# A change to a kernel

A Trainium2 kernel in raw Bass. Each change is traced through the code before it is run; then its result is given, and at the end why.

## The inputs

The reference program's inputs, by name, type and shape:

~~~text
L0_attn_x: float32 [2, 1024, 128]
L0_attn_Wq: float32 [512, 128]
L0_attn_Wk: float32 [512, 128]
L0_attn_Wv: float32 [1024, 128]
L0_attn_Wa: float32 [1024, 128]
L0_attn_ba: float32 [1024]
L0_attn_Wb: float32 [8, 128]
L0_attn_bb: float32 [8]
L0_attn_Wg: float32 [1024, 128]
L0_attn_Wo: float32 [128, 1024]
L0_attn_qc_w: float32 [512, 1, 4]
L0_attn_qc_b: float32 [512]
L0_attn_kc_w: float32 [512, 1, 4]
L0_attn_kc_b: float32 [512]
L0_attn_vc_w: float32 [1024, 1, 4]
L0_attn_vc_b: float32 [1024]
L0_attn_ln_w: float32 [128]
L0_attn_ln_b: float32 [128]
L0_ffn_router_w: float32 [8, 128]
L0_ffn_w1: float32 [128, 1536]
L0_ffn_w2: float32 [1536, 128]
L1_attn_w_kv_down: float32 [128, 128]
L1_attn_w_kv_up: float32 [128, 2048]
L1_attn_w_q: float32 [128, 1024]
L1_attn_w_out: float32 [1024, 128]
L1_ffn_W_router: float32 [128, 8]
L1_ffn_b_router: float32 [8]
L1_ffn_W1: float32 [8, 128, 512]
L1_ffn_b1: float32 [8, 512]
L1_ffn_W2: float32 [8, 512, 128]
L1_ffn_b2: float32 [8, 128]
~~~

## The kernel

This version passes the check below. Parts that the changes do not touch are left out, as marked.

~~~python
from contextlib import ExitStack
import concourse.bass as bass
from concourse import mybir
F32 = mybir.dt.float32
BF16 = mybir.dt.bfloat16
I32, U32 = mybir.dt.int32, mybir.dt.uint32
ALU = mybir.AluOpType
ACT = mybir.ActivationFunctionType
AX = mybir.AxisListType
P = 128
B, T, C = 2, 1024, 128
NT = B * T // P
H, DK, DV, TAPS = 8, 64, 128, 4
G = H * DK // P
# ... lines 15 to 17 left out
NC = TS // CH
BK = 4
NB = CH // BK
# ... lines 21 to 26 left out
        self.order = self.items(slots)
# ... lines 28 to 37 left out
    def kept(self, count):
        f, n = divmod(count, len(self.order))
        if f >= NS:
            f, n = NS - 1, count - (NS - 1) * len(self.order)
        filled = self.order * f + self.order_of(f)[:n]
        vector = filled[-1] in self.by_vector
        return vector, sum((item in self.by_vector) == vector for item in filled)
class Chain:
    def __init__(self, engine, semaphore):
        self.engine, self.semaphore, self.count = engine, semaphore, 0
    def step(self, instruction):
        self.count += 1
        instruction.then_inc(self.semaphore, 1)
        self.engine.wait_ge(self.semaphore, self.count)
def stage_end(nc, sems):
    numbers = sorted(s.num for s in sems)
    first = [n for n in numbers if n - 1 not in numbers]
    last = [n for n in numbers if n + 1 not in numbers]
    for lo, hi in zip(first, last):
        nc.gpsimd.sem_clear(range(lo, hi + 1))
    nc.all_engine_barrier()
def make_constants(nc, pool, made, cst):
    ch = Chain(pool, made)
    select = nc.gpsimd.affine_select
    for name, value in (("ident", 1.0), ("centre", 1.0 / P - 1.0)):
        fill = 0.0 if name == "ident" else 1.0 / P
        ch.step(nc.gpsimd.memset(cst[name][:, :], value))
        ch.step(select(out=cst[name][:, :], in_=cst[name][:, :], pattern=[[-1, P]], compare_op=ALU.is_equal,
                       fill=fill, base=0, channel_multiplier=1))
# ... lines 67 to 75 left out
    for part in range(2):
# ... lines 77 to 93 left out
        ch.step(select(out=v, in_=v, pattern=[[-2 * BK, G]], compare_op=ALU.is_ge, fill=0.0, base=0,
                       channel_multiplier=1))
        ch.step(select(out=v, in_=v, pattern=[[2 * BK, G]], compare_op=ALU.is_ge, fill=0.0, base=2 * BK - 1,
                       channel_multiplier=-1))
    ch.step(nc.gpsimd.memset(cst["above_diag"][:, :], 0.0))
    ch.step(select(out=cst["above_diag"][:, :], in_=cst["above_diag"][:, :], pattern=[[-1, P]],
                   compare_op=ALU.is_ge, fill=-1e30, base=0, channel_multiplier=1))
    ch.step(nc.gpsimd.memset(cst["lower"][:, :, :], 1.0))
    ch.step(select(out=cst["lower"][:, :, :], in_=cst["lower"][:, :, :], pattern=[[1, NE], [-1, NE]],
                   compare_op=ALU.is_gt, fill=0.0, base=0, channel_multiplier=0))
    ch.step(nc.gpsimd.memset(cst["ident16"][:, :], 1.0))
    ch.step(select(out=cst["ident16"][:, :], in_=cst["ident16"][:, :], pattern=[[-1, P]],
                   compare_op=ALU.is_equal, fill=0.0, base=0, channel_multiplier=1))
def delta_attention(nc, cst, ps, d, res):
    with ExitStack() as ctx:
        def sb(name, shape, dt=F32):
            return ctx.enter_context(nc.sbuf_tensor(name, shape, dt))
# ... lines 111 to 115 left out
        N = B * TS
        HALF = 4 * N
        PAD = LOOK + 1
        xT = sb("xT", [P, B, PAD + T])
# ... lines 120 to 158 left out
                def _(pool):
                    nc.gpsimd.memset(xT[:, :, 0:PAD], 0.0)
                    nc.gpsimd.memset(res[:, 0, :], 0.0)
                    make_constants(nc, pool, cst_made, cst)
                    nc.gpsimd.memset(mt[:, :, :, :, :], 0.0)
# ... lines 164 to 196 left out
        sq = sb("sq", [P, H * N])
# ... lines 198 to 209 left out
        S = {n: sem("a_" + n) for n in names.split()}
# ... lines 211 to 215 left out
        dve_chain, pool_chain = sem("a_dve_chain"), sem("a_pool_chain")
# ... lines 217 to 232 left out
        BANKS = (3, 6, 7)
# ... lines 234 to 390 left out
        tt, ts, stt = nc.vector.tensor_tensor, nc.vector.tensor_scalar, nc.vector.scalar_tensor_tensor
# ... lines 392 to 459 left out
        def pool_prepare(pool, ring, f, nx, part, after=None):
# ... lines 461 to 559 left out
            def _(sp):
                sp_spread_rates(sp, only_pre, 0, 0)
                sp_store_ends(sp, only_pre, 0, 0)
                sp.wait_ge(S["ends_stored"], 16)
                sp.wait_ge(load_late, 16 * 2)
            @block.scalar
            def _(act):
                for item in only_pre.order:
                    act_item(act, only_pre, 0, 0, item)
                for half in range(2):
                    act_diagonal(act, 0, 0, half)
                act.wait_ge(w_ready[0], 1)
                nc.scalar.copy(kt[:, 0, :], first_products[:, 2 * P:3 * P]).then_inc(wt_kept[0], 1)
# ... lines 573 to 629 left out
                def turn(cc, b, i):
                    pe.wait_ge(w_ready[b], NB * cc + i + 1)
                    if turned:
                        pe.wait_ge(*turned[-1])
                    pe.transpose(ps[:, 2, 0:P], w[:, b, :, :, :].rearrange("p i h s -> p (i h s)"),
                                 cst["ident"][:, :]).then_inc(wt_ready[b], 1)
                    turned.append((wt_kept[b], NB * cc + i + 1))
# ... lines 637 to 814 left out
        E = {n: sem("a_end_" + n) for n in ends_of}
        with nc.Block() as block:
            @block.tensor
            def _(pe):
# ... lines 819 to 824 left out
                of = o[:, 1, :, :, :].rearrange("p h b t -> p (h b t)")
                for k in range(2):
                    pe.matmul(ps[:, k, :], lhsT=cst["centre"][:, :], rhs=of[:, k * HALF:(k + 1) * HALF], start=True,
                              stop=True).then_inc(E["centred"], 1)
# ... lines 829 to 834 left out
                pe.wait_ge(E["squared"], 2)
# ... lines 836 to 842 left out
            def _(act):
                def norm(k, values):
                    act.wait_ge(E["scaled"], 2 * k + 2)
                    nc.scalar.activation(values, values, ACT.Identity, bias=ln_b[:, 0:1], scale=ln_w[:, 0:1]).then_inc(
                        E["normed"], 1)
                for k in range(2):
                    part = slice(k * HALF, (k + 1) * HALF)
                    act.wait_ge(E["centred"], k + 1)
                    nc.scalar.activation(sq_last[:, part], ps[:, k, :], ACT.Square).then_inc(E["squared"], 1)
                    nc.scalar.copy(cs_last[:, part], ps[:, k, :])
                act.wait_ge(E["var_done"], 1)
                nc.scalar.copy(var_rows[:, :], ps[:, 4, 0:PART]).then_inc(E["var_kept"], 1)
                norm(0, cs[:, :])
                for k in range(2):
                    act.wait_ge(E["gate_done"], k + 1)
                    nc.scalar.activation(gate_last[:, k * HALF:(k + 1) * HALF], ps[:, 2 + k, :], ACT.Tanh, scale=0.5).then_inc(
# ... lines 859 to 861 left out
            def _(pool):
                ch = Chain(pool, pool_chain)
                pool_rstd(pool, ch, both, 0)
# ... lines 865 to 875 left out
            def _(dve):
                def scale(values, factors):
                    for k in range(2):
                        part = slice(k * HALF, (k + 1) * HALF)
                        nc.vector.tensor_tensor(values[:, part], values[:, part], factors[:, part], ALU.mult).then_inc(
                            E["scaled"], 1)
# ... lines 882 to 887 left out
                def add(n):
                    dve.wait_ge(E["out_done"], n + 1)
                    tile = res[:, NS - 1 + n:NS + n, :]
                    nc.vector.tensor_tensor(tile, tile, ps[:, 6 + n, 0:C].unsqueeze(1), ALU.add)
                scale(cs, sq)
                gating(0, cs, gate)
                add(0)
                dve.wait_ge(S["rstd_in"], 16)
                scale(cs_last, sq_last)
                dve.wait_ge(E["gate_kept"], 2)
# ... lines 898 to 1168 stand in the diff
def softmax_attention(nc, ctx, cst, ps, weights, xT, yT, blank):
    HD = AH * AD
    wdown, wq, wkv = weights
    with ExitStack() as own:
        def sb(n, shape, dt=F32):
            return own.enter_context(nc.sbuf_tensor("b_" + n, shape, dt))
        def sem(n):
            return ctx.enter_context(nc.semaphore("b_" + n))
# ... lines 1177 to 1181 left out
        nmax, total, inv = sb("nmax", [P, 2, 4]), sb("total", [P, 2, 4]), sb("inv", [P, 2, 4])
# ... lines 1183 to 1189 left out
        s_done, max_done, exp_done, recip_done, spread_done, t_done, t_kept_a, t_kept_v, o_done, recip_kept, y_done = (
            sem(n) for n in ("s_done", "max_done", "exp_done", "recip_done", "spread_done", "t_done", "t_kept_a",
# ... lines 1192 to 1199 left out
        def tiles(w, long):
# ... lines 1201 to 1204 left out
        def chunks(w):
            out = []
            for long in (False, True):
                n = 2 * tiles(w, long)
                for c in range((n + 3) // 4):
                    out.append((long, 4 * c, min(4 * c + 4, n), (1, 3, 0, 2)[c] if long else 4 + c))
            return out
        CHUNKS = 5
        by_scalar = (False, True, False, True, False)
        def kept_chunk(w, c):
            count = sum(x == by_scalar[c] for x in by_scalar)
# ... lines 1216 to 1219 left out
        ROUND = [("q", 0), ("v", 0), ("q", 1), ("q", 2), ("v", 1), ("q", 3), ("k", 0), ("v", 2), ("k", 1), ("k", 2),
# ... lines 1221 to 1227 left out
        def kept_until(hp, n):
            mine = ROUND[:n]
            done = sum(p[0] == "v" for p in mine)
            return 8 * hp + len(mine) - done, 4 * hp + done
        with nc.Block() as block:
            @block.tensor
            def _(pe):
                def project(hp, bank, piece):
                    kind, m = piece
# ... lines 1237 to 1242 left out
                    else:
                        for t in range(4):
                            n = 4 * m + t
                            mm = pe.matmul(bank[:, t * P:(t + 1) * P], lhsT=latT[:, n * P:(n + 1) * P],
                                           rhs=wkv[:, HD + hp * P:HD + (hp + 1) * P], start=True, stop=True,
                                           skip_group_check=True)
# ... lines 1249 to 1451 left out
BLOCKS = TOP * NT // HALVES + NE - 1
STRETCH = NE * SLOTS + NE * P
ROW = C + 1
J = F1 // P
DOWN = F1 + J + C
def sparse_experts(nc, ctx, cst, ps, wout, yT, res, xT, weights, loads, blank, out):
    w1, w2, wr, br = weights
    GT, PARTS = 4, NT // 4
    PG, K, AHEAD = PARTS // HALVES, HALVES * BLOCKS, 8
    LOWEST = -3.0e38
    x_dram, y_dram = blank
    with ExitStack() as own:
        def sb(n, shape, dt=F32):
            return own.enter_context(nc.sbuf_tensor("s_" + n, shape, dt))
# ... lines 1466 to 1469 left out
        S = {n: ctx.enter_context(nc.semaphore("s_" + n)) for n in names}
# ... lines 1471 to 1474 left out
        before, ones = sb("before", [P, P]), sb("ones", [P, P])
        count_i, count = sb("count_i", [P, BLOCKS], I32), sb("count", [P, BLOCKS])
        small_i, region, order = sb("small_i", [P, 2, NE], I32), sb("region", [P, NE]), sb("order", [P, NE])
        place = sb("place", [P, GT, TOP, NT // GT, 1], I32)
        total, mean, var, std = (sb(n, [P, NT]) for n in ("total", "mean", "var", "std"))
        sq = sb("sq", [P, NT, C])
        score, hit, first, second = (sb(n, [P, GT, NE]) for n in ("score", "hit", "first", "second"))
        best = sb("best", [P, NT, TOP])
        where = sb("where", [P, GT])
        chosen = sb("chosen", [P, PARTS, TOP, GT, NE])
# ... lines 1485 to 1497 left out
        hT = sb("hT", [P, 2, J, P])
# ... lines 1499 to 1501 left out
        wide, square = [P, GT, C], [P, GT, NE]
        def of(x, s):
            return x[:, GT * s:GT * s + GT]
        def small(s):
            return ps[:, 1, 0:256] if s == PARTS - 1 else ps[:, 6 + s % 2, 0:256]
        def hidden(k, j):
            return ps[:, 6 + k % 2, j * P:(j + 1) * P] if j < J - 1 else ps[:, 2 + k % 2, 0:P]
# ... lines 1509 to 1512 left out
        with nc.Block() as block:
# ... lines 1514 to 1679 left out
                def squares(s):
                    act.wait_ge(S["centred"], s + 1)
                    nc.scalar.activation(of(sq, s), of(res, s), ACT.Square).then_inc(S["squared"], 1)
                def root(s):
                    act.wait_ge(S["summed"], s + 1)
                    nc.scalar.activation(of(std, s), of(var, s), ACT.Sqrt, bias=cst["eps"][:, 0:1], scale=1.0 / C).then_inc(
                        S["rooted"], 1)
                def keep_x(s):
                    act.wait_ge(S["turned"], s + 1)
                    nc.scalar.copy(xT[:, s * GT * P:(s + 1) * GT * P], ps[:, 4 + s % 2, :]).then_inc(S["xT_kept"], 1)
                    for w in range(TOP):
                        nc.scalar.copy(row[:, :, w, s, 0:C], of(res, s)).then_inc(S["row_kept"], 1)
# ... lines 1692 to 1728 left out
            def _(dve):
# ... lines 1730 to 1734 left out
                def centre(s, done):
                    ch.step(reduce(of(total, s), of(res, s), axis=AX.X, op=ALU.add))
                    ch.step(ts(of(mean, s), of(total, s), 1.0 / C, None, ALU.mult))
                    tt(of(res, s), of(res, s), of(mean, s).unsqueeze(2).to_broadcast(wide), ALU.subtract).then_inc(S[done], 1)
                def variance(s, squared, done):
                    dve.wait_ge(S[squared], s + 1)
                    reduce(of(var, s), of(sq, s), axis=AX.X, op=ALU.add).then_inc(S[done], 1)
                def scale(s, rooted, done):
                    dve.wait_ge(S[rooted], s + 1)
                    ch.step(nc.vector.reciprocal(of(std, s), of(std, s)))
                    tt(of(res, s), of(res, s), of(std, s).unsqueeze(2).to_broadcast(wide), ALU.mult).then_inc(S[done], 1)
# ... lines 1746 to 1820 left out
                def keep_y(k):
# ... lines 1822 to 1824 left out
                    tt(yb[:, k % AHEAD, :], ps[:, k % 2, 0:C], w2s[:, k % 3, F1 + J:DOWN], ALU.add).then_inc(S["y_kept"], 1)
                def share_out():
                    dve.wait_ge(S["exp_done"], 1)
# ... lines 1828 to 1834 left out
                def mix_part(s):
                    dve.wait_ge(yl_in[s], 16)
                    for w in range(TOP):
                        for n in range(GT * s, GT * s + GT):
                            last = nc.vector.scalar_tensor_tensor(out=res[:, n, :], in0=yl[:, n, w, :], scalar=share[:, w, n:n + 1],
# ... lines 1840 to 1852 left out
                dve.wait_ge(S["wr_in"], 16 * len(loads[0]))
# ... lines 1854 to 1893 left out
                        mix(n)
                keep_y(K - 1)
                finish(0, PARTS - PG)
                for s in range(PARTS - PG, PARTS):
                    mix_part(s)
                    centre(s, "out_centred")
                    if s > PARTS - PG:
                        variance(s - 1, "out_squared", "out_summed")
# ... lines 1902 to 1908 stand in the diff
        def sb(name, shape, dt=F32):
            return ctx.enter_context(nc.sbuf_tensor(name, shape, dt))
        ps = ctx.enter_context(nc.psum_tensor("ps", [P, 8, 512], F32))
        cst = {"ident": sb("ident", [P, P]), "centre": sb("centre", [P, P]), "mean_col": sb("mean_col", [P, 1]), "minus_half": sb("minus_half", [P, H]), "mean_rows": sb("mean_rows", [P, 32]),
               "head_sum": sb("head_sum", [P, 32]), "head_masks": sb("head_masks", [P, 2, P]), "eps": sb("eps", [P, 1]),
               "pair_rows": sb("pair_rows", [P, G]), "lower": sb("lower", [P, NE, NE]),
               "above_diag": sb("above_diag", [P, P], BF16),
               "ident16": sb("ident16", [P, P], BF16)}
        stream = sb("stream", [P, 1 + NT, C])
# ... lines 1918 to 1940 stand in the diff
        x_dram = nc.dram_tensor("slots_dram", (rows_sent, ROW), F32).ap()
        y_dram = nc.dram_tensor("out_rows_dram", (TOP * NT * P + rows_sent, C), F32).ap()
        softmax_attention(nc, ctx, cst, ps, (wdown, wq, wkv), xT, yT, (fill, zero, x_dram))
        w1, w2, wr = sb("f1_w1", [C, NE * F1]), sb("f1_w2", [P, NE * DOWN]), sb("f1_wr", [C, NE])
        br = sb("f1_br", [P, NE])
        route_pairs = [(wr[:, :], d["f1_wr"]), (br[:, :], d["f1_br"].partition_broadcast(P))]
        down = w2[:, :].rearrange("p (e f) -> p e f", e=NE)
        f1_pairs = [(w1[:, :].rearrange("c (e f) -> c e f", e=NE), d["f1_w1"]),
# ... lines 1949 to 1984 left out
~~~

## The check

Each version is built for the chip and then run in the instruction-level simulator with its race detector on. The run must end, and the outputs must be finite and agree with the reference within bounds. A version can fail by a data race, a semaphore race, a deadlock, NaN or inf, wrong values, a read of memory that it has not written, or a refusal by the build. The simulator fills memory that was never written with NaN and refuses most reads of bytes that still belong to an earlier tile.

## Change 1, to the kernel above

~~~diff
--- before.py
+++ after.py
@@ -898,271 +898,304 @@
                 gating(1, cs_last, gate_last)
                 add(1)
         stage_end(nc, every + list(E.values()))
-def layer_norm(nc, ctx, cst, ps, res, xT, name, loads=(), arrived=(), out=None):
-    GT = 4
-    groups = range(NT // GT)
+NE = 8
+TOP = 2
+F0_WIDTHS = [128] * 4 + [256] * 4
+def first_experts(nc, ctx, cst, ps, res, xT, weights, loads):
+    w1, w2, wr = weights
+    GT, PARTS, RING = 4, NT // 4, 4
+    LOWEST = -3.0e38
+    tiles = [w // P for w in F0_WIDTHS]
+    first = [sum(tiles[:e]) for e in range(NE + 1)]
+    total_tiles, last = first[NE], NE * PARTS - 1
+    KINDS = "VAG"
     with ExitStack() as own:
         def sb(n, shape, dt=F32):
-            return own.enter_context(nc.sbuf_tensor(f"{name}_{n}", shape, dt))
-        total, mean, var, std = (sb(n, [P, NT]) for n in ("total", "mean", "var", "std"))
-        sq = sb("sq", [P, NT, C])
-        centred, squared, summed, rooted, done, turned, stored, chain = (
-            ctx.enter_context(nc.semaphore(f"{name}_{n}")) for n in
-            ("centred", "squared", "summed", "rooted", "done", "turned", "stored", "chain"))
-        wide = [P, GT, C]
-        def of(x, g):
-            return x[:, GT * g:GT * g + GT]
+            return own.enter_context(nc.sbuf_tensor("e_" + n, shape, dt))
+        names = ("order_made wr_in w_in late_in centred0 squared0 summed0 rooted0 inverted0 done0 turned0 kept0 logits scored weighed "
+                 "centred1 squared1 summed1 rooted1 inverted1 done1 turned1 kept1 up relu_done rect_v rect_a rect_g down added "
+                 "chain pool_chain").split()
+        S = {n: ctx.enter_context(nc.semaphore("e_" + n)) for n in names}
+        order_i, order = sb("order_i", [P, NE], I32), sb("order", [P, NE])
+        total, mean, var, std = (sb(n, [P, 2, NT]) for n in ("total", "mean", "var", "std"))
+        sq = sb("sq", [P, 2, GT, C])
+        score, left, hit = sb("score", [P, GT, NE]), sb("left", [P, GT, NE]), sb("hit", [P, GT, NE])
+        chosen = sb("chosen", [P, 2, GT, NE])
+        best, where = sb("best", [P, GT]), sb("where", [P, GT])
+        comb = sb("comb", [P, NT, NE])
+        relu = sb("relu", [P, RING, 512])
+        hT = sb("hT", [P, 2, 2, 512])
+        wide, square = [P, GT, C], [P, GT, NE]
+        def of(x, s):
+            return x[:, GT * s:GT * s + GT]
+        def chunks(E):
+            s, e = divmod(E, NE)
+            return [(m, s * total_tiles + m) for m in range(first[e], first[e + 1])]
+        def until(E):
+            return E // NE * total_tiles + first[E % NE + 1]
+        def kind(M):
+            return KINDS[M % 3]
+        def kept(k, count):
+            return sum(kind(M) == k for M in range(count))
+        def rect_of(k):
+            return S["rect_" + k.lower()]
+        def place(E, m):
+            return hT[:, E % 2, m - first[E % NE], :]
         with nc.Block() as block:
             @block.sync
             def _(sp):
-                for semaphore, pairs in loads:
+                for semaphore, pairs in zip(("wr_in", "w_in", "late_in"), loads):
                     for dst, src in pairs:
-                        sp.dma_start(dst, src).then_inc(semaphore, 16)
-                for semaphore, transfers in arrived:
-                    sp.wait_ge(semaphore, 16 * transfers)
-                if out is not None:
-                    for g in groups:
-                        sp.wait_ge(done, g + 1)
-                        sp.dma_start(of(out, g), of(res, g)).then_inc(stored, 16)
-                    sp.wait_ge(stored, 16 * len(groups))
+                        sp.dma_start(dst, src).then_inc(S[semaphore], 16)
+                sp.wait_ge(S["late_in"], 16 * len(loads[2]))
+            @block.tensor
+            def _(pe):
+                def turn(s, k):
+                    pe.wait_ge(S[f"done{k}"], s + 1)
+                    if k == 0 and s:
+                        pe.wait_ge(S["kept0"], s)
+                    if k == 0 and s >= 3:
+                        pe.wait_ge(S["kept1"], s - 2)
+                    if k == 1 and s + 2 < PARTS:
+                        pe.wait_ge(S["kept0"], s + 3)
+                    if k == 1 and s:
+                        pe.wait_ge(S["kept1"], s)
+                    for t in range(GT):
+                        mm = pe.transpose(ps[:, 6, t * P:(t + 1) * P], res[:, GT * s + t, :], cst["ident"][:, :])
+                    mm.then_inc(S[f"turned{k}"], 1)
+                def logit(s):
+                    pe.wait_ge(S["kept0"], s + 1)
+                    if s == 0:
+                        pe.wait_ge(S["wr_in"], 16 * len(loads[0]))
+                    for t in range(GT):
+                        n = GT * s + t
+                        mm = pe.matmul(ps[:, 7, t * NE:(t + 1) * NE], lhsT=xT[:, n * P:(n + 1) * P], rhs=wr[:, :], start=True,
+                                       stop=True, skip_group_check=True)
+                    mm.then_inc(S["logits"], 1)
+                def up(E):
+                    s = E // NE
+                    pe.wait_ge(S["kept0"], s + 1)
+                    if E == 0:
+                        pe.wait_ge(S["w_in"], 16 * len(loads[1]))
+                    for m, M in chunks(E):
+                        if M >= 4:
+                            if kind(M - 4) == "V":
+                                pe.wait_ge(S["rect_v"], kept("V", M - 3))
+                            else:
+                                pe.wait_ge(S["relu_done"], M - 3)
+                        pe.matmul(ps[:, M % 4, :], lhsT=w1[:, m * P:(m + 1) * P], rhs=xT[:, s * 512:(s + 1) * 512], start=True,
+                                  stop=True).then_inc(S["up"], 1)
+                def down(E):
+                    e = E % NE
+                    for k in KINDS:
+                        if kept(k, until(E)):
+                            pe.wait_ge(rect_of(k), kept(k, until(E)))
+                    if E >= 2:
+                        pe.wait_ge(S["added"], GT * (E - 1))
+                    for t in range(GT):
+                        for j in range(tiles[e]):
+                            mm = pe.matmul(ps[:, 4 + E % 2, t * P:(t + 1) * P], lhsT=hT[:, E % 2, j, t * P:(t + 1) * P],
+                                           rhs=w2[:, first[e] + j, :], start=(j == 0), stop=(j == tiles[e] - 1),
+                                           skip_group_check=True)
+                    mm.then_inc(S["down"], 1)
+                turn(0, 0)
+                logit(0)
+                up(0)
+                for E in range(last + 1):
+                    s, e = divmod(E, NE)
+                    if E < last:
+                        up(E + 1)
+                    down(E)
+                    if e == 3 and s + 1 < PARTS:
+                        turn(s + 1, 0)
+                    if e == 4 and s + 1 < PARTS:
+                        logit(s + 1)
+                    if e == 6 and s:
+                        turn(s - 1, 1)
+                turn(PARTS - 1, 1)
+            @block.scalar
+            def _(act):
+                def squares(s, k):
+                    act.wait_ge(S[f"centred{k}"], s + 1)
+                    if s or k:
+                        act.wait_ge(S[f"summed{k}"], s)
+                    nc.scalar.activation(sq[:, k, :, :], of(res, s), ACT.Square).then_inc(S[f"squared{k}"], 1)
+                def root(s, k):
+                    act.wait_ge(S[f"summed{k}"], s + 1)
+                    nc.scalar.activation(of(std[:, k], s), of(var[:, k], s), ACT.Sqrt, bias=cst["eps"][:, 0:1],
+                                         scale=1.0 / C).then_inc(S[f"rooted{k}"], 1)
+                def keep_x(s, k):
+                    act.wait_ge(S[f"turned{k}"], s + 1)
+                    if k:
+                        act.wait_ge(S["down"], NE * (s + 1))
+                    nc.scalar.copy(xT[:, s * GT * P:(s + 1) * GT * P], ps[:, 6, :]).then_inc(S[f"kept{k}"], 1)
+                def sigmoid(s):
+                    act.wait_ge(S["logits"], s + 1)
+                    if s:
+                        act.wait_ge(S["weighed"], s)
+                    nc.scalar.activation(score[:, :, :], ps[:, 7, 0:GT * NE].rearrange("p (t e) -> p t e", t=GT),
+                                         ACT.Sigmoid).then_inc(S["scored"], 1)
+                def rectify(E):
+                    for m, M in chunks(E):
+                        act.wait_ge(S["up"], M + 1)
+                        if M >= RING:
+                            act.wait_ge(rect_of(kind(M - RING)), kept(kind(M - RING), M - RING + 1))
+                        nc.scalar.activation(relu[:, M % RING, :], ps[:, M % 4, :], ACT.Relu).then_inc(S["relu_done"], 1)
+                        if kind(M) == "A":
+                            act.wait_ge(S["relu_done"], M + 1)
+                            if E >= 2:
+                                act.wait_ge(S["down"], E - 1)
+                            nc.scalar.activation(place(E, m), relu[:, M % RING, :], ACT.Square).then_inc(S["rect_a"], 1)
+                squares(0, 0)
+                root(0, 0)
+                keep_x(0, 0)
+                sigmoid(0)
+                rectify(0)
+                for E in range(last + 1):
+                    s, e = divmod(E, NE)
+                    if E < last:
+                        rectify(E + 1)
+                    if s + 1 < PARTS:
+                        if e == 1:
+                            squares(s + 1, 0)
+                        if e == 2:
+                            root(s + 1, 0)
+                        if e == 4:
+                            keep_x(s + 1, 0)
+                    if s:
+                        if e == 4:
+                            squares(s - 1, 1)
+                        if e == 5:
+                            root(s - 1, 1)
+                        if e == 7:
+                            keep_x(s - 1, 1)
+                    if e == 5 and s + 1 < PARTS:
+                        sigmoid(s + 1)
+                squares(PARTS - 1, 1)
+                root(PARTS - 1, 1)
+                keep_x(PARTS - 1, 1)
+            @block.gpsimd
+            def _(pool):
+                def scale(s, k):
+                    pool.wait_ge(S[f"inverted{k}"], s + 1)
+                    nc.gpsimd.tensor_tensor(of(res, s), of(res, s), of(std[:, k], s).unsqueeze(2).to_broadcast(wide),
+                                            ALU.mult).then_inc(S[f"done{k}"], 1)
+                def rectify(E):
+                    for m, M in chunks(E):
+                        if kind(M) == "G":
+                            pool.wait_ge(S["relu_done"], M + 1)
+                            if E >= 2:
+                                pool.wait_ge(S["down"], E - 1)
+                            nc.gpsimd.tensor_tensor(place(E, m), relu[:, M % RING, :], relu[:, M % RING, :], ALU.mult).then_inc(
+                                S["rect_g"], 1)
+                ch = Chain(pool, S["pool_chain"])
+                ch.step(nc.gpsimd.iota(order_i[:, :], pattern=[[-1, NE]], base=NE, channel_multiplier=0))
+                nc.gpsimd.tensor_copy(order[:, :], order_i[:, :]).then_inc(S["order_made"], 1)
+                rectify(0)
+                for E in range(last + 1):
+                    s, e = divmod(E, NE)
+                    if E < last:
+                        rectify(E + 1)
+                    if e == 2 and s + 1 < PARTS:
+                        scale(s + 1, 0)
+                    if e == 5 and s:
+                        scale(s - 1, 1)
             @block.vector
             def _(dve):
-                ch = Chain(dve, chain)
-                for g in groups:
-                    ch.step(nc.vector.tensor_reduce(of(total, g), of(res, g), axis=AX.X, op=ALU.add))
-                    ch.step(nc.vector.tensor_scalar(of(mean, g), of(total, g), 1.0 / C, None, ALU.mult))
-                    nc.vector.tensor_tensor(of(res, g), of(res, g), of(mean, g).unsqueeze(2).to_broadcast(wide),
-                                            ALU.subtract).then_inc(centred, 1)
-                for g in groups:
-                    dve.wait_ge(squared, g + 1)
-                    nc.vector.tensor_reduce(of(var, g), of(sq, g), axis=AX.X, op=ALU.add).then_inc(summed, 1)
-                for g in groups:
-                    dve.wait_ge(rooted, g + 1)
-                    ch.step(nc.vector.reciprocal(of(std, g), of(std, g)))
-                    nc.vector.tensor_tensor(of(res, g), of(res, g), of(std, g).unsqueeze(2).to_broadcast(wide),
-                                            ALU.mult).then_inc(done, 1)
-            @block.scalar
-            def _(act):
-                for g in groups:
-                    act.wait_ge(centred, g + 1)
-                    nc.scalar.activation(of(sq, g), of(res, g), ACT.Square).then_inc(squared, 1)
-                for g in groups:
-                    act.wait_ge(summed, g + 1)
-                    nc.scalar.activation(of(std, g), of(var, g), ACT.Sqrt, bias=cst["eps"][:, 0:1], scale=1.0 / C).then_inc(
-                        rooted, 1)
-                if xT is not None:
-                    for g in groups:
-                        act.wait_ge(turned, g + 1)
-                        nc.scalar.copy(xT[:, g * GT * P:(g + 1) * GT * P], ps[:, g, :])
-            @block.tensor
-            def _(pe):
-                if xT is not None:
-                    for g in groups:
-                        pe.wait_ge(done, g + 1)
-                        for t in range(GT):
-                            mm = pe.transpose(ps[:, g, t * P:(t + 1) * P], res[:, GT * g + t, :], cst["ident"][:, :])
-                        mm.then_inc(turned, 1)
-NE = 8
-TOP = 2
-def route(nc, ctx, cst, ps, xT, wr, bias, comb, name):
-    with ExitStack() as own:
-        def sb(n, shape):
-            return own.enter_context(nc.sbuf_tensor(f"{name}_{n}", shape, F32))
-        score, shifted, part = sb("score", [P, NT, NE]), sb("shifted", [P, NT, NE]), sb("part", [P, NT, NE])
-        above, equal = sb("above", [P, NT, NE, NE]), sb("equal", [P, NT, NE, NE])
-        rank, total = sb("rank", [P, NT, NE]), sb("total", [P, NT])
-        logits, scored, shift_done, exp_done, chain = (ctx.enter_context(nc.semaphore(f"{name}_{n}")) for n in
-                                                       ("logits", "scored", "shift_done", "exp_done", "chain"))
-        out = ps[:, 7, 0:NT * NE].rearrange("p (n e) -> p n e", n=NT)
-        square = [P, NT, NE, NE]
-        with nc.Block() as block:
-            @block.tensor
-            def _(pe):
-                for n in range(NT):
-                    mm = pe.matmul(out[:, n, :], lhsT=xT[:, n * P:(n + 1) * P], rhs=wr[:, :], start=True, stop=True,
-                                   skip_group_check=True)
-                mm.then_inc(logits, 1)
-            @block.scalar
-            def _(act):
-                if bias is None:
-                    act.wait_ge(logits, 1)
-                    nc.scalar.activation(score[:, :, :], out, ACT.Sigmoid).then_inc(scored, 1)
-                else:
-                    act.wait_ge(shift_done, 1)
-                    nc.scalar.activation(part[:, :, :], shifted[:, :, :], ACT.Exp).then_inc(exp_done, 1)
-            @block.vector
-            def _(dve):
-                ch = Chain(dve, chain)
-                if bias is None:
-                    dve.wait_ge(scored, 1)
-                    value = score
-                else:
-                    dve.wait_ge(logits, 1)
-                    ch.step(nc.vector.tensor_tensor(score[:, :, :], out, bias[:, :].unsqueeze(1).to_broadcast([P, NT, NE]), ALU.add))
-                    ch.step(nc.vector.tensor_reduce(total[:, :], score[:, :, :], axis=AX.X, op=ALU.max))
-                    nc.vector.tensor_tensor(shifted[:, :, :], score[:, :, :], total[:, :].unsqueeze(2).to_broadcast([P, NT, NE]),
-                                            ALU.subtract).then_inc(shift_done, 1)
-                    value = part
-                other = score[:, :, :].unsqueeze(2).to_broadcast(square)
-                mine = score[:, :, :].unsqueeze(3).to_broadcast(square)
-                nc.vector.tensor_tensor(above[:, :, :, :], other, mine, ALU.is_gt)
-                ch.step(nc.vector.tensor_tensor(equal[:, :, :, :], other, mine, ALU.is_equal))
-                ch.step(nc.vector.tensor_tensor(equal[:, :, :, :], equal[:, :, :, :],
-                                                cst["lower"][:, :, :].unsqueeze(1).to_broadcast(square), ALU.mult))
-                ch.step(nc.vector.tensor_tensor(above[:, :, :, :], above[:, :, :, :], equal[:, :, :, :], ALU.add))
-                ch.step(nc.vector.tensor_reduce(rank[:, :, :], above[:, :, :, :], axis=AX.X, op=ALU.add))
-                ch.step(nc.vector.tensor_scalar(rank[:, :, :], rank[:, :, :], TOP - 0.5, None, ALU.is_lt))
-                if bias is not None:
-                    dve.wait_ge(exp_done, 1)
-                ch.step(nc.vector.tensor_tensor(comb[:, :, :], rank[:, :, :], value[:, :, :], ALU.mult))
-                ch.step(nc.vector.tensor_reduce(total[:, :], comb[:, :, :], axis=AX.X, op=ALU.add))
-                if bias is None:
-                    ch.step(nc.vector.tensor_scalar(total[:, :], total[:, :], 1e-20, None, ALU.add))
-                ch.step(nc.vector.reciprocal(total[:, :], total[:, :]))
-                ch.step(nc.vector.tensor_tensor(comb[:, :, :], comb[:, :, :], total[:, :].unsqueeze(2).to_broadcast([P, NT, NE]),
-                                                ALU.mult))
-def experts(nc, ctx, cst, ps, xT, res, comb, w1, w2, widths, b1, b2, name):
-    tiles = [w // P for w in widths]
-    first = [sum(tiles[:e]) for e in range(NE + 1)]
-    most = max(tiles)
-    QT = 4
-    PASSES = 2
-    with ExitStack() as own:
-        def sb(n, shape):
-            return own.enter_context(nc.sbuf_tensor(f"{name}_{n}", shape, F32))
-        hT = sb("hT", [P, 2, most, 512])
-        relu = sb("relu", [P, 2, 512])
-        acc = sb("acc", [P, QT, C])
-        now = sb("now", [P, PASSES, QT, NE])
-        nowT = sb("nowT", [NE, QT, P])
-        sems = {n: ctx.enter_context(nc.semaphore(f"{name}_{n}")) for n in
-                "up rect_a rect_v relu_done kept_v down added start turned turned_kept bias_done chain".split()}
-        total = first[NE]
-        squared = b1 is None
-        with nc.Fori(0, NT // QT // PASSES) as it:
-            def part(s):
-                return PASSES * it + s
-            def hidden(E):
-                s, e = divmod(E, NE)
-                return [(m, s * total + m) for m in range(first[e], first[e + 1])]
-            def hidden_until(E):
-                return E // NE * total + first[E % NE + 1]
-            with nc.Block() as block:
-                @block.tensor
-                def _(pe):
-                    def up(E):
-                        for m, M in hidden(E):
-                            if M >= 4:
-                                if squared:
-                                    pe.wait_ge(sems["rect_v"], M - 3)
-                                else:
-                                    pe.wait_ge(sems["rect_v" if m % 2 else "rect_a"], (M - 4) // 2 + 1)
-                            pe.matmul(ps[:, m % 4, :], lhsT=w1[:, m * P:(m + 1) * P], rhs=xT[:, bass.ts(part(E // NE), 512)],
-                                      start=True, stop=True).then_inc(sems["up"], 1)
-                    def down(E):
-                        e = E % NE
-                        if squared:
-                            pe.wait_ge(sems["rect_v"], hidden_until(E))
-                        else:
-                            pe.wait_ge(sems["rect_a"], (hidden_until(E) + 1) // 2)
-                            pe.wait_ge(sems["rect_v"], hidden_until(E) // 2)
-                        if E >= 2:
-                            pe.wait_ge(sems["added"], QT * (E - 1))
-                        for t in range(QT):
-                            for j in range(tiles[e]):
-                                mm = pe.matmul(ps[:, 4 + e % 2, t * P:(t + 1) * P], lhsT=hT[:, e % 2, j, t * P:(t + 1) * P],
-                                               rhs=w2[:, first[e] + j, :], start=(j == 0), stop=(j == tiles[e] - 1),
-                                               skip_group_check=True)
-                        mm.then_inc(sems["down"], 1)
-                    def bias(s):
-                        pe.wait_ge(sems["start"], 1)
-                        for t in range(QT):
-                            mm = pe.transpose(ps[0:NE, 6, t * P:(t + 1) * P], now[:, s, t, :], cst["ident"][:, :])
-                        mm.then_inc(sems["turned"], 1)
-                        pe.wait_ge(sems["turned_kept"], s + 1)
-                        for t in range(QT):
-                            mm = pe.matmul(ps[:, 7, t * P:(t + 1) * P], lhsT=nowT[:, t, :], rhs=b2[:, :], start=True, stop=True,
-                                           skip_group_check=True)
-                        mm.then_inc(sems["bias_done"], 1)
-                    up(0)
-                    if not squared:
-                        bias(0)
-                    for E in range(PASSES * NE):
-                        if E + 1 < PASSES * NE:
-                            up(E + 1)
-                            if (E + 1) % NE == 0 and not squared:
-                                bias((E + 1) // NE)
-                        down(E)
-                def place(e, m):
-                    return hT[:, e % 2, m - first[e], :]
-                @block.scalar
-                def _(act):
-                    for E in range(PASSES * NE):
-                        e = E % NE
-                        if e == 0 and not squared:
-                            act.wait_ge(sems["turned"], E // NE + 1)
-                            nc.scalar.copy(nowT[:, :, :], ps[0:NE, 6, :].rearrange("p (t e) -> p t e", t=QT)).then_inc(
-                                sems["turned_kept"], 1)
-                        for m, M in hidden(E):
-                            if squared:
-                                act.wait_ge(sems["up"], M + 1)
-                                if M >= 2:
-                                    act.wait_ge(sems["rect_v"], M - 1)
-                                nc.scalar.activation(relu[:, m % 2, :], ps[:, m % 4, :], ACT.Relu).then_inc(sems["relu_done"], 1)
-                            elif m % 2 == 0:
-                                act.wait_ge(sems["up"], M + 1)
-                                if E >= 2:
-                                    act.wait_ge(sems["down"], E - 1)
-                                nc.scalar.activation(place(e, m), ps[:, m % 4, :], ACT.Relu, bias=b1[:, m:m + 1]).then_inc(
-                                    sems["rect_a"], 1)
-                @block.vector
-                def _(dve):
-                    ch = Chain(dve, sems["chain"])
-                    def rectify(E):
-                        e = E % NE
-                        for m, M in hidden(E):
-                            if not squared and m % 2 == 0:
-                                continue
+                ch = Chain(dve, S["chain"])
+                tt, ts, reduce = nc.vector.tensor_tensor, nc.vector.tensor_scalar, nc.vector.tensor_reduce
+                def centre(s, k):
+                    if k:
+                        dve.wait_ge(S["added"], GT * NE * (s + 1))
+                    ch.step(reduce(of(total[:, k], s), of(res, s), axis=AX.X, op=ALU.add))
+                    ch.step(ts(of(mean[:, k], s), of(total[:, k], s), 1.0 / C, None, ALU.mult))
+                    tt(of(res, s), of(res, s), of(mean[:, k], s).unsqueeze(2).to_broadcast(wide), ALU.subtract).then_inc(
+                        S[f"centred{k}"], 1)
+                def variance(s, k):
+                    dve.wait_ge(S[f"squared{k}"], s + 1)
+                    reduce(of(var[:, k], s), sq[:, k, :, :], axis=AX.X, op=ALU.add).then_inc(S[f"summed{k}"], 1)
+                def invert(s, k):
+                    dve.wait_ge(S[f"rooted{k}"], s + 1)
+                    nc.vector.reciprocal(of(std[:, k], s), of(std[:, k], s)).then_inc(S[f"inverted{k}"], 1)
+                def scale(s, k):
+                    dve.wait_ge(S[f"inverted{k}"], s + 1)
+                    tt(of(res, s), of(res, s), of(std[:, k], s).unsqueeze(2).to_broadcast(wide), ALU.mult).then_inc(
+                        S[f"done{k}"], 1)
+                def pick(values, mine):
+                    ch.step(reduce(best[:, :], values, axis=AX.X, op=ALU.max))
+                    ch.step(tt(hit[:, :, :], values, best[:, :].unsqueeze(2).to_broadcast(square), ALU.is_equal))
+                    ch.step(tt(hit[:, :, :], hit[:, :, :], order[:, :].unsqueeze(1).to_broadcast(square), ALU.mult))
+                    ch.step(reduce(where[:, :], hit[:, :, :], axis=AX.X, op=ALU.max))
+                    ch.step(tt(mine, hit[:, :, :], where[:, :].unsqueeze(2).to_broadcast(square), ALU.is_equal))
+                def choose(s):
+                    dve.wait_ge(S["scored"], s + 1)
+                    if s == 0:
+                        dve.wait_ge(S["order_made"], 1)
+                    pick(score[:, :, :], chosen[:, 0, :, :])
+                    ch.step(nc.vector.scalar_tensor_tensor(out=left[:, :, :], in0=chosen[:, 0, :, :], scalar=LOWEST,
+                                                           in1=score[:, :, :], op0=ALU.mult, op1=ALU.add))
+                    pick(left[:, :, :], chosen[:, 1, :, :])
+                def weigh(s):
+                    cb = of(comb, s)
+                    ch.step(tt(hit[:, :, :], chosen[:, 0, :, :], chosen[:, 1, :, :], ALU.add))
+                    ch.step(tt(cb, hit[:, :, :], score[:, :, :], ALU.mult))
+                    ch.step(reduce(best[:, :], cb, axis=AX.X, op=ALU.add))
+                    ch.step(ts(best[:, :], best[:, :], 1e-20, None, ALU.add))
+                    ch.step(nc.vector.reciprocal(best[:, :], best[:, :]))
+                    ch.step(tt(cb, cb, best[:, :].unsqueeze(2).to_broadcast(square), ALU.mult))
+                    nc.vector.memset(where[:, :], 0.0).then_inc(S["weighed"], 1)
+                def rectify(E):
+                    for m, M in chunks(E):
+                        if kind(M) == "V":
                             if E >= 2:
-                                dve.wait_ge(sems["down"], E - 1)
-                            if squared:
-                                dve.wait_ge(sems["relu_done"], M + 1)
-                                nc.vector.tensor_tensor(place(e, m), ps[:, m % 4, :], relu[:, m % 2, :], ALU.mult).then_inc(
-                                    sems["rect_v"], 1)
-                            else:
-                                dve.wait_ge(sems["up"], M + 1)
-                                nc.vector.tensor_scalar(place(e, m), ps[:, m % 4, :], b1[:, m:m + 1], 0.0, ALU.add,
-                                                        ALU.max).then_inc(sems["rect_v"], 1)
-                    def begin(s):
-                        mine = res[:, bass.ts(part(s), QT), :]
-                        if squared:
-                            ch.step(nc.vector.tensor_copy(acc[:, :, :], mine))
-                        else:
-                            dve.wait_ge(sems["bias_done"], s + 1)
-                            ch.step(nc.vector.tensor_tensor(acc[:, :, :], mine, ps[:, 7, :].rearrange("p (t c) -> p t c", t=QT),
-                                                            ALU.add))
-                    nc.vector.tensor_copy(now[:, :, :, :], comb[:, bass.ts(it, PASSES * QT), :].rearrange(
-                        "p (s t) e -> p s t e", s=PASSES)).then_inc(sems["start"], 1)
-                    dve.wait_ge(sems["start"], 1)
-                    rectify(0)
-                    begin(0)
-                    for E in range(PASSES * NE):
-                        s, e = divmod(E, NE)
-                        if E + 1 < PASSES * NE:
-                            rectify(E + 1)
-                        dve.wait_ge(sems["down"], E + 1)
-                        if E >= 1:
-                            dve.wait_ge(sems["added"], QT * E)
-                        for t in range(QT):
-                            nc.vector.scalar_tensor_tensor(out=acc[:, t, :], in0=ps[:, 4 + e % 2, t * P:(t + 1) * P],
-                                                           scalar=now[:, s, t, e:e + 1], in1=acc[:, t, :], op0=ALU.mult,
-                                                           op1=ALU.add).then_inc(sems["added"], 1)
-                        if e == NE - 1:
-                            dve.wait_ge(sems["added"], QT * (E + 1))
-                            ch.step(nc.vector.tensor_copy(res[:, bass.ts(part(s), QT), :], acc[:, :, :]))
-                            if s + 1 < PASSES:
-                                begin(s + 1)
-            stage_end(nc, list(sems.values()))
+                                dve.wait_ge(S["down"], E - 1)
+                            dve.wait_ge(S["relu_done"], M + 1)
+                            tt(place(E, m), ps[:, M % 4, :], relu[:, M % RING, :], ALU.mult).then_inc(S["rect_v"], 1)
+                def add(E):
+                    s, e = divmod(E, NE)
+                    dve.wait_ge(S["down"], E + 1)
+                    if E:
+                        dve.wait_ge(S["added"], GT * E)
+                    for t in range(GT):
+                        n = GT * s + t
+                        nc.vector.scalar_tensor_tensor(out=res[:, n, :], in0=ps[:, 4 + E % 2, t * P:(t + 1) * P],
+                                                       scalar=comb[:, n, e:e + 1], in1=res[:, n, :], op0=ALU.mult,
+                                                       op1=ALU.add).then_inc(S["added"], 1)
+                centre(0, 0)
+                variance(0, 0)
+                invert(0, 0)
+                scale(0, 0)
+                choose(0)
+                weigh(0)
+                rectify(0)
+                for E in range(last + 1):
+                    s, e = divmod(E, NE)
+                    if E < last:
+                        rectify(E + 1)
+                    add(E)
+                    if s + 1 < PARTS:
+                        if e == 0:
+                            centre(s + 1, 0)
+                        if e == 1:
+                            variance(s + 1, 0)
+                        if e == 2:
+                            invert(s + 1, 0)
+                        if e == 6:
+                            choose(s + 1)
+                        if e == 7:
+                            weigh(s + 1)
+                    if s:
+                        if e == 3:
+                            centre(s - 1, 1)
+                        if e == 4:
+                            variance(s - 1, 1)
+                        if e == 5:
+                            invert(s - 1, 1)
+                centre(PARTS - 1, 1)
+                variance(PARTS - 1, 1)
+                invert(PARTS - 1, 1)
+                scale(PARTS - 1, 1)
+        stage_end(nc, list(S.values()))
 AH, AD = 16, 64
 NP = AH // 2
 TT = T // P
@@ -1902,7 +1935,6 @@
                         scale(s - 1, "out_rooted", "out_done")
                 variance(PARTS - 1, "out_squared", "out_summed")
                 scale(PARTS - 1, "out_rooted", "out_done")
-F0_WIDTHS = [128] * 4 + [256] * 4
 F1_WIDTHS = [F1] * NE
 def program(nc, d, out):
     with ExitStack() as ctx:
@@ -1918,23 +1950,17 @@
         res = stream[:, 1:, :]
         delta_attention(nc, cst, ps, d, stream)
         xT = sb("xTn", [C, B * T])
-        comb = sb("comb", [P, NT, NE])
         HD = AH * AD
         wdown, wout = sb("wdown", [C, P]), sb("wout", [P, NP, C])
         wq, wkv = sb("wq", [C, HD]), sb("wkv", [P, 2 * HD])
-        f0_loaded, attention_loaded, f1_loaded = (ctx.enter_context(nc.semaphore(n)) for n in
-                                                  ("f0_loaded", "attention_loaded", "f1_loaded"))
         with ExitStack() as own:
             ff = sum(F0_WIDTHS)
             w1, w2, wr = (own.enter_context(nc.sbuf_tensor(n, shape, F32)) for n, shape in
                           (("f0_w1", [C, ff]), ("f0_w2", [P, ff // P, C]), ("f0_wr", [C, NE])))
-            layer_norm(nc, ctx, cst, ps, res, xT, "n0", arrived=[(f0_loaded, 3)], loads=[
-                (f0_loaded, [(wr[:, :], d["f0_wr"]), (w1[:, :], d["f0_w1"]), (w2[:, :, :], d["f0_w2"])]),
-                (attention_loaded, [(wdown[:, :], d["w_kv_down"]), (wq[:, 0:HD], d["w_q"]), (wkv[:, 0:2 * HD], d["w_kv_up"]),
-                                    (wout[:, :, :], d["w_out"])])])
-            route(nc, ctx, cst, ps, xT, wr, None, comb, "r0")
-            experts(nc, ctx, cst, ps, xT, res, comb, w1, w2, F0_WIDTHS, None, None, "f0")
-        layer_norm(nc, ctx, cst, ps, res, xT, "n1", arrived=[(attention_loaded, 4)])
+            first_experts(nc, ctx, cst, ps, res, xT, (w1, w2, wr), (
+                [(wr[:, :], d["f0_wr"])], [(w1[:, :], d["f0_w1"]), (w2[:, :, :], d["f0_w2"])],
+                [(wdown[:, :], d["w_kv_down"]), (wq[:, 0:HD], d["w_q"]), (wkv[:, 0:2 * HD], d["w_kv_up"]),
+                 (wout[:, :, :], d["w_out"])]))
         yT = sb("b_yT", [P, NP, B * T])
         rows_sent = HALVES * STRETCH
         fill, zero = sb("fill", [P, rows_sent // P], I32), sb("zero", [P, C])
~~~

### Trace

1. The diff, in order.
- `layer_norm`, `route` and `experts` go, with their waits and their `Fori` loop. `NE`, `TOP` and `F0_WIDTHS` move above `first_experts`.
- `first_experts` has PARTS=4, GT=4, RING=4, 32 expert steps E and 12 tiles per part. Tiles M use banks M%4, down results banks 4+E%2, transposes bank 6 and logits bank 7.
- sync loads on `wr_in`, `w_in` and `late_in`. PE has `turn`, `logit`, `up` and `down`. ACT has squares, root, keep_x, sigmoid and relu. Pool has order, scale and the G squares. DVE has centring, choice, V squares and `add`.
- It ends with `stage_end` over the new semaphores.
- `program` drops `comb`, three semaphores and the calls "n0", "r0", "f0" and "n1".

2. Names and space. `first` = [0,1,2,3,4,6,8,10,12]. There are 32 new semaphores. The removed ones number 8+5+13+8+3 = 37, so the count falls. New buffers per partition: sq 4 KiB, relu 8, hT 8, small ones about 2. With w1 and w2 (12), the outer weights, xT and stream, the stage stays far below the limit. `NE` is read inside earlier functions only when they are called. Whether left-out lines still call a removed function cannot be seen.

3. Loads. PE waits `wr_in` 16 before `logit(0)` and `w_in` 32 before `up(0)`. sync waits `late_in` 64, all four transfers, so no partial count is used.

4. Bank 6. The PE order is turn (0,0), (1,0), (2,0), (0,1), (3,0), (1,1), (2,1), (3,1). Does each one wait for the copy of its predecessor? (1,0) needs kept0≥1 and (2,0) needs kept0≥2. (0,1) needs kept0≥3. (3,0) has `pe.wait_ge(S["kept1"], s - 2)`, which is 1. (1,1) needs kept0≥4, (2,1) kept1≥2 and (3,1) kept1≥3. Each is exactly the previous user.

5. Up banks and relu ring. Tile 4 reuses bank 0 after tile 0 (V): rect_v ≥ kept("V",1)=1. Tile 5 follows tile 1 (A): relu_done≥2, enough because only ACT read that bank. Tile 7 follows tile 3 (V): rect_v≥kept("V",4)=2. relu slot 0 at M=4 waits for rect_v 1, slot 1 for rect_a 1, slot 2 for rect_g 1. DVE reads a bank only after `relu_done` M+1, so ACT and DVE do not collide on it.

6. hT and down. E writes slot E%2 after down≥E-1, meaning down(E-2) has finished. down(0) needs until=1: V 1, and A and G are skipped at zero. down(31) needs until=48, 16 of each kind. Banks 4 and 5: down(2) waits added≥4, which is add(0). Each t group finishes its j matmuls before the next start. The Trainium skill's PSUM page says a first matmul clears the bank's bits and not its data, so finished columns survive.

7. Bank 7. Is logit(1) ordered after sigmoid(0)'s read? sigmoid(0) raises scored, then come choose(0), weigh(0), add(0) and added, and down(2) waits for added before PE reaches logit(1). That path closes it.

8. xT. keep_x(s,1) overwrites part s. Its wait `act.wait_ge(S["down"], NE * (s + 1))` is 8 for s=0. MATMULs complete in program order, so every up and the logit of that part have read it.

9. res. Centre, square, sum, root, invert and scale are linked by semaphores for both k. Part 1 is scaled by Pool at E=2; PE transposes after done0≥2; add(8) waits for down≥9, behind that transpose. centre(0,1) at E=11 waits added≥32, exactly part 0's total. In `add`, the wait for GT*E covers each row's previous write.

10. Two engines raise done0 and done1. Can another increment meet a wait? done0: DVE raises the first; Pool's second needs inverted0≥2, which is centred and rooted after add(0), itself behind turn(0,0). done1: Pool raises 1 to 3 and DVE the fourth. centre(3,1) waits added≥128, so down(31) is done, and PE passed turn(2,1), with its wait done1≥3, at E=30. Ordered.

11. sq, std, score and where. squares(s,k) waits summed≥s; the case s=0,k=1 is a wait for 0, harmless. std goes ACT, DVE, then Pool by rooted and inverted. sigmoid(1) waits weighed≥1, after the stepped read of score. The unstepped memset of `where` precedes the next `pick`, but that one waits for scored, which waited for weighed, so no overlap remains.

12. Values. order = 8..1, so the maximum of hit*order is the lowest tied index, and `mine` is one-hot. `left` is -3e38+score at the chosen place, finite, and score elsewhere. weigh computes (c0+c1)*score / (sum+1e-20), matching the removed rule. Every entry of comb in the part is written before `add`.

13. Deadlock, first part. PE issues up(1) then down(0). down(0) needs rect_v 1, from DVE after weigh(0); that needs sigmoid(0), which ACT issues before rectify(0). At E=0 DVE centres part 1, at E=1 ACT squares and DVE sums, at E=2 ACT roots, DVE inverts and Pool scales. Each engine issues rectify(E+1) first, so Pool blocked on inverted0 holds no tile needed by down(2) or by relu for E=3. PE turns at E=3 and ACT copies at E=4, after up(5) was issued.

14. Deadlock, middle and end. At E=12 ACT does keep_x(2,0), then squares(0,1); centre(0,1) came at DVE's E=11. DVE sums at E=12. At E=13 ACT roots, then sigmoid(2), whose logit was issued at E=12; DVE inverts and Pool scales. PE turn(0,1) at E=14 needs kept0≥3, given at ACT's E=12. DVE choose(2) at E=14 has scored 3. The tail (3,1) runs alone: centre, squares, variance, root, invert, DVE scale, turn, keep_x. No cycle.

15. Operand rules. Pool touches only SBUF: relu, hT, res, std, order_i, order. DVE's products and `scalar_tensor_tensor` take one PSUM input each. Each matmul output is within one bank.

16. Ending. The final kept1=4 and weighed=4 are not waited on before `sem_clear`. The `Block` exit comes first; its body is not printed, but the old `layer_norm` handed res and xT to the next stage over that exit alone, so it orders engines.

17. Weighing. No fault is found. The riskiest new access is the shared bank 6 with interleaved passes, closed by the kept0/kept1 waits of step 4; next is done1 raised by two engines, closed by step 10. The remaining risk lies in left-out callers and detector strictness. The forecast is a pass.

Verdict before the run: it passes the check (chance of passing: 84 in 100).

### Result

The version passed the check. It also gave the right result on a Trainium2 chip.

## Why change 1 passed

A near version deadlocked:

~~~text
DeadlockException: Deadlock detected!
simulate(): machine quiescent with 14 timeline(s) still parked — deadlock:
  Core 0: ACT waits for PE, PE waits for ACT.
  Core 0: ACT is stuck at I-17937 (EventSemaphore, just before kernel.py:1041): e_up (Sem198) is 18 and must be >= 19. PE I-17517 (Matmult, kernel.py:984) would add 1, but comes 5 instructions after I-17511, where PE is stuck; 29 more instructions would add to it.
  Core 0: PE is stuck at I-17511 (Matmult, kernel.py:962): e_kept1 (Sem197) is 0 and must be >= 1. ACT I-17975 (TensorCopy, kernel.py:1029) would add 1, but comes 26 instructions after I-17937, where ACT is stuck; 3 more instructions would add to it.
[cut]
~~~

From that version to this one:

~~~diff
--- before.py
+++ after.py
@@ -953,10 +953,12 @@
                 def turn(s, k):
                     pe.wait_ge(S[f"done{k}"], s + 1)
-                    if k == 1 and s < PARTS - 1:
-                        pe.wait_ge(S["kept0"], s + 2)
+                    if k == 0 and s:
+                        pe.wait_ge(S["kept0"], s)
+                    if k == 0 and s >= 3:
+                        pe.wait_ge(S["kept1"], s - 2)
+                    if k == 1 and s + 2 < PARTS:
+                        pe.wait_ge(S["kept0"], s + 3)
                     if k == 1 and s:
                         pe.wait_ge(S["kept1"], s)
-                    if k == 0 and s >= 2:
-                        pe.wait_ge(S["kept1"], s - 1)
                     for t in range(GT):
                         mm = pe.transpose(ps[:, 6, t * P:(t + 1) * P], res[:, GT * s + t, :], cst["ident"][:, :])
~~~

PE's program uses bank 6 in the order (0,0), (1,0), (2,0), (0,1), (3,0), (1,1), (2,1), (3,1). This follows from `if e == 3 and s + 1 < PARTS` and `if e == 6 and s`: `turn(2, 0)` comes at E=11, `turn(0, 1)` only at E=14.

The near version made `turn(2, 0)` wait for `kept1` ≥ 1 through `s - 1`. That increment is `keep_x(0, 1)`, which waits for `turned1` from `turn(0, 1)`, behind the stuck PE. The message matches: `e_kept1` is 0 and must be 1. PE had issued `up(12)`, the tiles up to M=17, so `e_up` is 18, and ACT in `rectify(13)` wants 19.

The passing lines `if k == 0 and s >= 3` with `s - 2` ask `kept1` ≥ 1 only of `turn(3, 0)`, at E=19. ACT supplies it at E=15, after `rectify(16)`, whose tiles PE issues at E=15. `turn(0, 1)` waits for `kept0` ≥ 3, given at ACT's E=12; `turn(1, 1)` waits for 4, given at E=20. Each transpose therefore waits for the copy of bank 6's previous user, and each such copy depends only on PE work issued earlier.

The deciding rule comes from the code: a queue must not wait for an increment that depends on its own later instructions. The message confirms it.

The trace in hindsight. The forecast was right. Step 4 decided it: it wrote out the real order of bank 6 and matched every threshold to the previous user. Step 14 placed `turn(0, 1)` against ACT's E=12, but gave no issue times for `turn(3, 0)` or `turn(1, 1)`, the waits at E=19 and E=22; both hold on recount.

One false step: step 2, "8+5+13+8+3 = 37". The removed `experts` list has 12 names, so the total is 36; the count still falls to 32.

Step 2 left open unseen callers, and step 16 rested on the unprinted `Block` exit. The pass settles that the build, the race detector and the hand-over raise no fault here; the separate chip run gave the right result.

To carry over. When two interleaved passes share one PSUM bank, write out the producing engine's real issue order and check that each reuse wait names the immediately preceding user, and that its increment needs nothing the waiting engine issues later.
